# A change to a kernel

A Trainium2 kernel in raw Bass. Each change is traced through the code before it is run; then its result is given, and at the end why.

## The kernel

This version passes the check below. Parts that the changes do not touch are left out, as marked.

~~~python
import math
from contextlib import ExitStack
import numpy as np
import concourse.bass as bass
from concourse import mybir
F32 = mybir.dt.float32
BF16 = mybir.dt.bfloat16
I32 = mybir.dt.int32
ALU = mybir.AluOpType
ACT = mybir.ActivationFunctionType
AX = mybir.AxisListType
P = 128
T = 2048
E = 256
KT = E // P
NT = T // P
CH = 512
NC = T // CH
TPC = CH // P
H = 16
D0 = E // H
HP = H // KT
HID = 1024
HT = HID // P
# ... lines 25 to 28 left out
F_BANK, T_BANK = 4, 6
# ... lines 30 to 36 left out
class Steps:
# ... lines 38 to 45 left out
    def link(self, ins):
        self.mark(ins)
        self.sync()
def constants():
    f = np.float32
    c = {}
    i = np.arange(P)
    c["ident"] = np.eye(P, dtype=f)
    freq = (f(1.0 / 1024.0) ** np.linspace(0.0, 1.0, D0 // 4, dtype=f)).astype(f)
    freq = np.concatenate([freq, np.zeros(D0 // 4, f)])
    th = np.arange(T, dtype=f)[:, None] * freq[None, :]
    cos, sin = np.cos(th).astype(f), np.sin(th).astype(f)
    rope = np.stack([np.concatenate([cos, cos], 1), np.concatenate([sin, -sin], 1)])
    c["rope0"] = np.ascontiguousarray(rope.reshape(2, NT, P, D0).transpose(2, 0, 1, 3))
    start = 2.0 ** (-2.0 ** (-(math.log2(H) - 3)))
    slopes = np.array([start * start ** h for h in range(H)], dtype=f)
    r = np.exp(-slopes.astype(np.float64)).astype(f).astype(np.float64)
    diff = i[None, :] - i[:, None]
    c["dmask"] = np.where(diff[:, None, :] >= 0, r[None, :, None] ** np.maximum(diff, 0)[:, None, :], 0.0).astype(f)
    c["kdecay"] = (r[None, :] ** (P - 1.0 - i[:, None])).astype(f)
    heads = (np.arange(E) // D0).reshape(KT, P).T
    c["qdecay"] = (r[heads][:, :, None] ** (i[None, None, :] + 1.0)).astype(f)
    c["chunkdecay"] = (r[heads] ** float(P)).astype(f)
    c["headmask"] = (i[:, None] // D0 == np.arange(HP)[None, :]).astype(f)
    c["blockdiag"] = (i[:, None] // D0 == i[None, :] // D0).astype(f)
    neg = f(-1e30)
    c["mask_q"] = np.where(i[None, :] <= i[:, None], f(0), neg)
    c["mask_k"] = np.where(i[:, None] <= i[None, :], f(0), neg)
    ahead = i[None, :] - i[:, None] % WIN3
    seen = (ahead > 0) & (ahead <= WIN3)
    begun = seen & ((i[:, None] >= WIN3) | (i[None, :] >= WIN3))
    c["mask_w"] = np.where(np.stack([begun, seen], 1), f(0), neg).astype(f)
    h = np.ones((1, 1), f)
    while h.shape[0] < P:
        h = np.block([[h, h], [h, -h]])
# ... lines 81 to 88 stand in the diff
    rope = np.stack([np.concatenate([cos, cos], 1), np.concatenate([-sin, sin], 1)])
    c["rope3"] = np.ascontiguousarray(rope.reshape(2, NT, P, 64).transpose(2, 0, 1, 3))
    return c
def setup(nc, ctx):
# ... lines 93 to 101 left out
    k.X = sb("X", [P, NT, E])
    k.XT = sb("XT", [P, KT, T])
    k.ident = sb("ident", [P, P])
    k.identb = sb("identb", [P, P], BF16)
# ... lines 106 to 112 left out
    k.arena = sb("arena", [P, 43520])
    k.PS = ctx.enter_context(nc.psum_tensor("PS", [P, 8, CH], F32))
# ... lines 115 to 117 left out
    def view(off, shape, dt=F32):
# ... lines 119 to 121 left out
        per = 4 if dt in (F32, I32) else 2
        words = n * per // 4
# ... lines 124 to 142 left out
def tail_act(k, act, n, c, bank=T_BANK):
    act.wait_ge(k.tr_done, n + 1)
    act.activation(k.XT[:, :, CH * c:CH * (c + 1)], k.PS[:, bank:bank + 2, :], ACT.Copy).then_inc(k.xt_done, 1)
# ... lines 146 to 148 left out
def tail_sum(k, dve, n, c, row_scale=None, bank=F_BANK):
    dve.wait_ge(k.f_ready, n + 1)
    F = k.PS[:, bank:bank + 2, :].rearrange("p b (j e) -> p (b j) e", e=E)
    X = k.X[:, TPC * c:TPC * (c + 1), :]
    if row_scale is None:
        dve.tensor_tensor(k.R[:, :, :], F, X, ALU.add).then_inc(k.r_done, 1)
# ... lines 155 to 159 left out
def tail_stats(k, dve, st, n):
    dve.wait_ge(k.r_done, n + 1)
    for j in range(TPC):
        last = dve.bn_stats(k.stats[:, j, :], k.R[:, j, :])
    st.link(last)
    for j in range(TPC):
        last = dve.bn_aggr(k.mv[:, j, :], k.stats[:, j, :])
    st.link(last)
    dve.tensor_scalar(k.ve[:, :], k.mv[:, :, 1], LN_EPS, None, ALU.add).then_inc(k.ve_done, 1)
def tail_norm(k, dve, n, c):
    X = k.X[:, TPC * c:TPC * (c + 1), :]
    dve.wait_ge(k.rstd_done, n + 1)
    for j in range(TPC):
        last = dve.tensor_scalar(X[:, j, :], k.R[:, j, :], k.mv[:, j, 0:1], k.rstd[:, j:j + 1],
                                 ALU.subtract, ALU.mult)
    last.then_inc(k.xn_done, 1)
def tail_dve(k, dve, st, n, c, row_scale=None, bank=F_BANK):
# ... lines 177 to 184 left out
    def take(shape, dt=F32):
        nonlocal o
        n = 1
        for s in shape[1:]:
            n *= s
        ap = v(o, shape, dt)
        o += n * (4 if dt == F32 else 2) // 4
        return ap
# ... lines 193 to 202 left out
    a.wo = take([P, KT, E])
# ... lines 204 to 223 left out
    a.qb, a.sc, a.at = s("l0_q_blocks"), s("l0_scores"), s("l0_scores_decayed")
# ... lines 225 to 228 left out
def l0_sp(k, sp, I):
# ... lines 230 to 239 left out
    for dst, src in loads:
        sp.dma_start(dst, src).then_inc(a.ld, 16)
    a.nld = 16 * len(loads)
L0_LOADS = 16 * 13
def l0_pe(k, pe):
    a, PS = k.l0, k.PS
# ... lines 246 to 280 left out
    def scores(t):
        pe.wait_ge(a.qb, t + 1)
        for u in range(4):
            n = 4 * t + u
            if n >= 4:
                pe.wait_ge(a.at, n - 3)
            last = pe.matmul(PS[:, u, :], a.KTr[:, t, u // 2, :],
                             a.QB[:, t % 2, u // 2, 4 * (u % 2):4 * (u % 2) + 4, :], start=True, stop=True)
            last.then_inc(a.sc, 1)
# ... lines 290 to 292 left out
    def out(t):
# ... lines 294 to 300 left out
        for kt in range(KT):
            pe.matmul(O[:, kt, :], a.KV[:, kt, :], a.QD[:, t, kt, :], start=True, stop=False)
            pe.wait_ge(a.at, 4 * t + 2 * kt + 2)
# ... lines 304 to 339 left out
def l0_act(k, act, st):
    a, PS = k.l0, k.PS
# ... lines 342 to 344 left out
    for t in range(NT):
# ... lines 346 to 349 left out
        act.activation(a.VM[:, t, :, 1, D0:2 * D0], v4[:, :, 1, :], ACT.Copy).then_inc(a.v_ev, 1)
        act.wait_ge(a.qkT, t + 1)
        act.activation(a.QT[:, t, :, :], PS[:, 4 + t % 2, 0:E].rearrange("p (h i) -> p h i", h=KT), ACT.Copy)
        act.activation(a.KTr[:, t, :, :], PS[:, 4 + t % 2, E:2 * E].rearrange("p (h i) -> p h i", h=KT),
                       ACT.Copy).then_inc(a.kT_ev, 1)
    for t in range(NT):
        act.wait_ge(a.o, t + 1)
        O = PS[:, 4 + t % 2, 0:E].rearrange("p (h i) -> p h i", h=KT)
        act.activation(a.QT[:, t, :, :], O, ACT.Copy).then_inc(a.o_ev, 1)
# ... lines 359 to 363 left out
def l0_pool(k, pool, st):
# ... lines 365 to 371 left out
    for t in range(NT):
# ... lines 373 to 376 left out
        pool.tensor_tensor(a.QK[:, t % 2, :], a.QK[:, t % 2, :], a.T1[:, t % 2, :], ALU.add).then_inc(a.y, 1)
        pool.wait_ge(a.y, t + 1)
        pool.tensor_tensor(a.KD[:, t, :].rearrange("p (h d) -> p h d", h=H),
                           a.QK[:, t % 2, E:2 * E].rearrange("p (h d) -> p h d", h=H),
                           bc(a.kdecay, 2, D0), ALU.mult).then_inc(a.kd, 1)
    for t in range(NT):
        pool.wait_ge(a.kT_ev, t + 1)
        if t >= 2:
            pool.wait_ge(a.sc, 4 * (t - 1))
# ... lines 386 to 392 left out
def l0_dve(k, dve, st):
    a, PS = k.l0, k.PS
    dve.wait_ge(a.ld, L0_LOADS)
    for kt in range(KT):
        last = dve.tensor_scalar(a.wo[:, kt, :], a.wo[:, kt, :], a.rmsw[:, kt:kt + 1], None, ALU.mult)
# ... lines 398 to 402 left out
    for t in range(NT):
# ... lines 404 to 413 left out
        dve.tensor_tensor(q[:, :, half:D0], x[:, :, 0:half], bc(sin[:, half:D0], 1, 2 * H), ALU.mult).then_inc(a.rot, 1)
# ... lines 415 to 418 left out
    def decay_scores(t):
        for u in range(4):
            dve.wait_ge(a.sc, 4 * t + u + 1)
            if t >= 2 and u == 0:
                dve.wait_ge(a.o, t - 1)
            dve.tensor_tensor(a.AT[:, t % 2, 4 * u:4 * u + 4, :], PS[:, u, :].rearrange("p (h i) -> p h i", h=4),
                              a.dmask[:, 4 * u:4 * u + 4, :], ALU.mult).then_inc(a.at, 1)
# ... lines 426 to 438 left out
    dve.tensor_scalar(a.rs, PS[:, 7, 0:NT], 1.0 / E, 1e-5, ALU.mult, ALU.add).then_inc(a.rs_v, 1)
    dve.wait_ge(a.rs_p, 1)
    for c in range(NC):
        tail_dve(k, dve, st, c, c, row_scale=a.rs)
# ... lines 443 to 451 left out
def f_tile(k, j, bank=F_BANK):
    return k.PS[:, bank + j // 2, E * (j % 2):E * (j % 2) + E]
def add_bias(k, pool, s, bias, sem):
    for c in range(NC):
        pool.wait_ge(k.tr_done, NC * s + c + 1)
        X = k.X[:, TPC * c:TPC * (c + 1), :]
        pool.tensor_tensor(X, X, bc(bias, 1, TPC), ALU.add).then_inc(sem, 1)
# ... lines 459 to 473 left out
def l0f_pe(k, pe):
# ... lines 475 to 477 left out
        last = pe.matmul(k.PS[:, 0, 0:E], k.ones[:, :], a.abs[:, kt, :], start=kt == 0, stop=kt == KT - 1)
    last.then_inc(a.sum, 1)
    pe.wait_ge(a.bwd, 1)
    def main(c):
        pe.wait_ge(k.xt_done, NC + c + 1)
        for j in range(TPC):
            t = TPC * c + j
            for kt in range(KT):
                last = pe.matmul(f_tile(k, j), k.XT[:, kt, P * t:P * (t + 1)], a.bw[:, kt, :],
# ... lines 487 to 503 left out
def l0f_dve(k, dve, st):
    a = k.l0f
    dve.wait_ge(a.ld, 32)
    st.link(dve.tensor_scalar(a.bw, a.w, 0.0, 2.0, ALU.is_ge, ALU.mult))
    st.link(dve.tensor_scalar(a.bw, a.bw, -1.0, None, ALU.add))
    dve.wait_ge(a.sum, 1)
    st.link(dve.tensor_scalar(a.alpha, k.PS[:, 0, 0:E], 1.0 / E, None, ALU.mult))
    st.link(dve.tensor_tensor(a.bw, a.bw, bc(a.alpha, 1, KT), ALU.mult))
    st.link(dve.tensor_tensor(a.bw, a.bw, a.w, ALU.subtract))
    dve.tensor_tensor(a.bw, a.bw, a.w, ALU.add).then_inc(a.bwd, 1)
    for c in range(NC):
        dve.wait_ge(a.biased, c + 1)
        tail_dve(k, dve, st, NC + c, c)
PARTS = 6
SROWS = PARTS * D0
# ... lines 519 to 531 stand in the diff
        self.blocks = []
        self.units = []
        self.last_unit = []
        for i in range(NI1):
            c, g = i // 4, i % 4
            for j in range(TPC * (c + 1)):
# ... lines 538 to 554 stand in the diff
        self.units_at, self.mt_at, self.den_at, self.rdt_at, self.out_at, self.turn_at, self.sum_at = {}, {}, {}, {}, {}, {}, {}
        done = 0
        for n in self.steps:
            upto = self.units_by(n)
            self.units_at[n] = range(done, upto)
            done = upto
        for i in range(NI1):
            self.mt_at[self.first[i] - 4] = i
            if i < NI1 - 2:
                self.den_at[self.first[i + 1] + 1] = i
            self.rdt_at[self.first[i + 1] + 3] = i
        self.den_at[self.nb] = NI1 - 2
        self.den_at[self.nb + 1] = NI1 - 1
        self.rdt_at[self.nb + 2] = self.rdt_at.pop(self.first[NI1 - 1] + 3)
# ... lines 569 to 576 left out
        for n in self.steps:
# ... lines 578 to 586 left out
            if 0 <= n + 1 < self.nb:
                for r in range(G1):
# ... lines 589 to 593 left out
    def units_by(self, n):
        for i in range(NI1):
            end = self.first[i] - AHEAD1
            if n <= end:
                if i == 0:
                    return self.last_unit[0] + 1
                begin = self.first[i - 1] - AHEAD1
                size = self.last_unit[i] - self.last_unit[i - 1]
                return self.last_unit[i - 1] + 1 + size * (n - begin) // (end - begin)
        return len(self.units)
P1 = Plan1()
PREP1_AT = {-7: 2, -5: 3}
def l1_alloc(k):
# ... lines 607 to 609 left out
    def take(shape, dt=F32):
        nonlocal o
        n = 1
        for s in shape[1:]:
            n *= s
        ap = v(o, shape, dt)
        o += n * (4 if dt == F32 else 2) // 4
# ... lines 617 to 628 stand in the diff
    a.wo = take([P, H // 4, E])
    a.bias = take([P, E])
    a.mq = take([P, P])
    a.mk = take([P, P])
    a.mqb = take([P, P], BF16)
    a.mkb = take([P, P], BF16)
    a.denrow = take([P, G1])
# ... lines 636 to 653 stand in the diff
    a.rx, a.an, a.biased = s("l1_sum_inverse_spread"), s("l1_heads_normed"), s("l1_x_biased")
L1_LOADS = 16 * 8
def l1_sp(k, sp, I):
    a = k.l1
    sp.wait_ge(k.xt_done, 2 * NC)
    w = lambda n: I[n].rearrange("(t p) e -> p t e", p=P)
    for dst, src in [(a.w[:, :, 0:E], w("L1_attn_Wq")), (a.w[:, :, E:QK1], w("L1_attn_Wk")),
# ... lines 661 to 680 stand in the diff
        if i >= 1:
# ... lines 682 to 697 stand in the diff
    b = 4 * min(c, 1)
    if c == 0:
        pe.wait_ge(a.ld, L1_LOADS)
        pe.wait_ge(k.xt_done, 2 * NC + 1)
    else:
        pe.wait_ge(k.xt_done, 3 * NC)
    if c >= 2:
        pe.wait_ge(a.res, c)
# ... lines 706 to 710 left out
    if c >= 2:
        pe.wait_ge(a.ev, 2 * c)
    for j in range(TPC):
        t = TPC * c + j
        for kt in range(KT):
            last = pe.matmul(PS[:, b + 3, D0 * t:D0 * (t + 1)], k.XT[:, kt, P * t:P * (t + 1)], a.w[:, kt, QK1:],
                             start=kt == 0, stop=kt == KT - 1)
    last.then_inc(a.prj, 1)
def l1_high(k, act, c):
# ... lines 720 to 752 stand in the diff
        pe.wait_ge(a.mp, i + 1)
        if x >= 3:
            pe.wait_ge(a.e2, x - 2)
        for t in range(TPC):
            last = pe.transpose(PSb[0:MROWS * G1, 4 + x % 3, P * t:P * (t + 1)],
                                a.Mp[:, i % 2, t, :, :].rearrange("p a h -> p (a h)"), k.identb[:, :])
        last.then_inc(a.s2, 1)
    def score(n, r):
        i, j, lo = P1.blocks[n]
        c, g = i // 4, i % 4
# ... lines 763 to 768 stand in the diff
        rows = SROWS + MROWS
        last = pe.matmul(PS[:, b, lo:CH], a.KS[0:rows, P * j:P * (j + 1)], a.QS[0:rows, G1 * g + r, CH * c + lo:CH * (c + 1)],
                         start=True, stop=j < TPC * c)
        if j >= TPC * c:
            last = pe.matmul(PS[:, b, lo:lo + P], k.identb[:, :], a.mkb, start=False, stop=True)
        last.then_inc(a.s2, 1)
    def value(n):
# ... lines 776 to 779 left out
        pe.wait_ge(a.e2, P1.score_ring[n, G1 - 1] + 1)
        for r in range(G1):
# ... lines 782 to 784 left out
    def sums(i):
        x = P1.den_ring[i]
        pe.wait_ge(a.ot, i + 1)
        if i >= NI1 - 2:
            b = T1_BANK + i - (NI1 - 2)
            pe.wait_ge(k.xt_done, 4 * NC - 1)
        else:
            b = 2 * (x % 2)
            if x >= 2:
                pe.wait_ge(a.m1, x - 1)
        for t in range(TPC):
            last = pe.matmul(PS[:, b, G1 * t:G1 * (t + 1)], a.OT[:, i % 2, P * t:P * (t + 1)], a.denrow, start=True, stop=True)
# ... lines 797 to 806 left out
    def out(c, j):
        t = TPC * c + j
        if j == 0:
            pe.wait_ge(a.an, 4 * (c + 1))
            pe.wait_ge(k.r_done, NC * 2 + c)
        if t == 0:
# ... lines 813 to 819 stand in the diff
        units = list(P1.units_at[n])
        half = (len(units) + 1) // 2
        scored = 0 <= n + 1 < P1.nb
        if n in P1.mt_at:
            if n < 0:
                pe.wait_ge(a.res, NC)
                pe.wait_ge(a.ev, 2 * NC)
# ... lines 827 to 829 left out
        for u in units[:half]:
# ... lines 831 to 837 left out
        for u in units[half:]:
# ... lines 839 to 854 left out
def l1_act(k, act, st):
    a, PS = k.l1, k.PS
    PSb = PS[:, :, :].bitcast(BF16)
    act.wait_ge(a.z, 1)
    def split(c):
        if c >= 1:
            l1_high(k, act, c)
        act.wait_ge(a.prj, 2 * c + 2)
# ... lines 863 to 869 stand in the diff
        if i >= 2:
            act.wait_ge(a.mrow, 16 * (i - 1))
        act.activation(a.MT[0:MROWS * G1, i % 2, :], PSb[0:MROWS * G1, 4 + x % 3, 0:CH], ACT.Copy).then_inc(a.e2, 1)
# ... lines 873 to 880 stand in the diff
            x = P1.score_ring[n, r]
            act.wait_ge(a.s2, x + 1)
            act.activation(a.PB[:, n % 3, r, lo:CH], PS[:, 4 + x % 3, lo:CH], ACT.Exp, scale=D0 ** -0.5).then_inc(a.e2, 1)
    def values_out(i):
        act.wait_ge(a.pv, P1.first[i + 1])
        if i >= 2:
            act.wait_ge(a.an, i - 1)
        act.activation(a.OT[:, i % 2, :], PS[:, 7, :], ACT.Copy).then_inc(a.ot, 1)
    def inverse_out(i):
        x = P1.rdt_ring[i]
        act.wait_ge(a.s2, x + 1)
        act.activation(a.RD[:, i % 2, :], PS[:, 4 + x % 3, :], ACT.Copy).then_inc(a.e2, 1)
    split(0)
    split(1)
    for n in P1.steps:
        if n in PREP1_AT:
            split(PREP1_AT[n])
        if n in P1.mt_at:
            maxima_rows(P1.mt_at[n])
        if 0 <= n + 1 < P1.nb:
            exps(n + 1)
        if n + 1 in P1.first[1:]:
            values_out(P1.first.index(n + 1) - 1)
# ... lines 904 to 908 left out
def l1_pool(k, pool, st):
    a = k.l1
    pool.memset(a.VX[:, :, D0:D0 + 1], 1.0)
    st.link(pool.memset(a.VX[:, :, D0 + 1:32], 0.0))
    pool.memset(a.wo, 0.0).then_inc(a.z, 1)
    pool.wait_ge(a.ld, L1_LOADS)
    pool.tensor_copy(a.mqb, a.mq).then_inc(a.z, 1)
# ... lines 916 to 925 stand in the diff
        part = lambda p: a.Mp[:, i % 2, :, p, :]
        st.link(pool.tensor_copy(part(0), nm))
        st.link(pool.tensor_tensor(a.Mr, nm, part(0), ALU.subtract))
        st.link(pool.tensor_copy(part(1), a.Mr))
        pool.tensor_tensor(part(2), a.Mr, part(1), ALU.subtract).then_inc(a.mp, 1)
    def spread(i):
        pool.wait_ge(a.m1, P1.den_ring[i] + 1)
        if i >= 2:
            pool.wait_ge(a.s2, P1.rdt_ring[i - 2] + 1)
        pool.tensor_copy(a.RX[:, i % 2, :, :, :], bc(a.RT[:, i % 2, :, :], 3, 32)).then_inc(a.rx, 1)
    def normed(i):
# ... lines 937 to 945 stand in the diff
        if n in P1.den_at:
            spread(P1.den_at[n])
        if n in P1.rdt_at:
            normed(P1.rdt_at[n])
        if n in P1.sum_at:
            tail_pool(k, pool, st, 2 * NC + P1.sum_at[n])
# ... lines 952 to 990 stand in the diff
        b = 2 * (x % 2) if i < NI1 - 2 else T1_BANK + i - (NI1 - 2)
        if i >= 2:
            dve.wait_ge(a.rx, i - 1)
        dve.reciprocal(a.RT[:, i % 2, :, :], PS[:, b, 0:TPC * G1].rearrange("p (t r) -> p t r", t=TPC)).then_inc(a.m1, 1)
    split(0)
    split(1)
# ... lines 997 to 1003 stand in the diff
        if n in P1.den_at:
            inverse(P1.den_at[n])
        if n in P1.sum_at:
            c = P1.sum_at[n]
            dve.wait_ge(a.biased, c + 1)
            tail_dve(k, dve, st, 2 * NC + c, c, bank=F1_BANK)
    dve.wait_ge(a.biased, NC)
    tail_dve(k, dve, st, 3 * NC - 1, NC - 1, bank=F1_BANK)
def glu_alloc(k, a, name, o):
    a.h = k.view(o, [P, 2, HT, CH])
    a.sil = k.view(o + 2 * HT * CH, [P, 2, CH])
# ... lines 1015 to 1017 left out
def glu_pe(k, pe, a, s, down_ready):
    PS = k.PS
    def up(c):
        pe.wait_ge(k.xt_done, NC * s + c + 1)
        for it in range(HT):
            n = HT * c + it
# ... lines 1024 to 1035 left out
    def main(c):
        if c + 1 < NC:
            up(c + 1)
        else:
            pe.wait_ge(a.h_s, HT * NC)
        if c == 0:
            down_ready()
        for j in range(TPC):
            for it in range(HT):
                last = pe.matmul(f_tile(k, j), a.h[:, c % 2, it, P * j:P * (j + 1)], a.down[:, it, :],
                                 start=it == 0, stop=it == HT - 1)
# ... lines 1047 to 1049 left out
def glu_act(k, act, a, s):
    for c in range(NC):
        for it in range(HT):
            n = HT * c + it
# ... lines 1054 to 1061 left out
def glu_dve(k, dve, st, a, s):
    def hidden(c):
        for it in range(HT):
            n = HT * c + it
# ... lines 1066 to 1071 left out
    for c in range(NC):
        if c + 1 < NC:
            hidden(c + 1)
        tail_dve(k, dve, st, NC * s + c, c)
def l1f_alloc(k):
    k.l1f = a = Names()
    v = k.view
    a.raw = v(0, [P, 2, KT, HID])
    a.rawd = v(4096, [P, HT, E])
    a.sc = v(6144, [P, 2, HID])
    a.scd = v(8192, [P, E])
    a.su = v(8448, [P, KT])
    a.sud = v(8450, [P, HT])
    a.had = v(8464, [P, P])
    a.bf = v(8704, [P, 2, KT, HID])
    a.up, a.gate = v(12800, [P, KT, HID]), v(14848, [P, KT, HID])
    a.bfd = v(16896, [P, HT, E])
    a.down = v(18944, [P, HT, E])
    glu_alloc(k, a, "l1f", 21000)
    a.ld = k.sem("l1f_ld")
    a.bf_s = k.sem("l1f_bf_s")
    a.bfd_s = k.sem("l1f_bfd_s")
    a.hmm = k.sem("l1f_hmm")
    a.hev = k.sem("l1f_hev")
    a.w = k.sem("l1f_w")
    a.wd = k.sem("l1f_wd")
    a.su_s = k.sem("l1f_su_s")
def l1f_sp(k, sp, I):
# ... lines 1100 to 1102 left out
    for dst, src in [(a.raw[:, 0, :, :], r(I["L1_ffn_W_up"])), (a.raw[:, 1, :, :], r(I["L1_ffn_W_gate"])),
                     (a.rawd, r(I["L1_ffn_W_down"])),
                     (a.sc, I["L1_ffn_Wscale_ug"].rearrange("(a i) -> a i", a=2).partition_broadcast(P)),
                     (a.scd, I["L1_ffn_Wscale_dp"].partition_broadcast(P)), (a.su, I["L1_ffn_SU_ug"]),
                     (a.sud, I["L1_ffn_SU_dp"]), (a.had, I["hadamard"])]:
        sp.dma_start(dst, src).then_inc(a.ld, 16)
def l1f_pe(k, pe):
    a, PS = k.l1f, k.PS
    pe.wait_ge(a.ld, 16 * 8)
    for m in range(2):
        pe.wait_ge(a.bf_s, m + 1)
        for n in range(4):
# ... lines 1115 to 1117 left out
            pe.matmul(PS[:, n, :], a.had, a.bf[:, m, n // 2, CH * (n % 2):CH * (n % 2) + CH],
                      start=True, stop=True).then_inc(a.hmm, 1)
    pe.wait_ge(a.bfd_s, 1)
    for n in range(4):
        pe.wait_ge(a.hev, 4 + n + 1)
        pe.matmul(PS[:, n, :], a.had, a.bfd[:, 2 * n:2 * n + 2, :], start=True, stop=True).then_inc(a.hmm, 1)
# ... lines 1124 to 1127 left out
def l1f_pool(k, pool, st):
# ... lines 1129 to 1131 left out
    src, dst = a.rawd, a.bfd
    for m in (4, 2, 1):
# ... lines 1134 to 1140 left out
        src, dst = dst, src
# ... lines 1142 to 1144 left out
def l1f_dve(k, dve, st):
    a, PS = k.l1f, k.PS
    dve.wait_ge(a.ld, 16 * 8)
    for m in range(2):
        dve.tensor_tensor(a.bf[:, m, 0, :], a.raw[:, m, 0, :], a.raw[:, m, 1, :], ALU.add)
        dve.tensor_tensor(a.bf[:, m, 1, :], a.raw[:, m, 0, :], a.raw[:, m, 1, :], ALU.subtract).then_inc(a.bf_s, 1)
    dve.tensor_scalar(a.su, a.su, 1.0 / math.sqrt(E), None, ALU.mult)
    st.link(dve.tensor_scalar(a.sud, a.sud, 1.0 / math.sqrt(HID), None, ALU.mult))
    for m, w in enumerate((a.up, a.gate)):
        for n in range(4):
            dve.wait_ge(a.hmm, 4 * m + n + 1)
            cols = slice(CH * (n % 2), CH * (n % 2) + CH)
# ... lines 1157 to 1168 left out
    def take(shape, dt=F32):
        nonlocal o
        n = 1
        for s in shape[1:]:
            n *= s
        ap = k.view(o, shape, dt)
        o += n
        return ap
# ... lines 1177 to 1202 left out
def l2_sp(k, sp, I):
# ... lines 1204 to 1206 left out
    for dst, src in [(a.wu, r(I["L2_attn_Wu"])), (a.wv, r(I["L2_attn_Wv"])), (a.wg1, r(I["L2_attn_Wg1"])),
# ... lines 1208 to 1210 left out
        sp.dma_start(dst, src).then_inc(a.ld, 16)
def l2_pe(k, pe):
    a, PS = k.l2, k.PS
    pe.wait_ge(a.ld, 16 * 10)
    def front(c):
        pe.wait_ge(k.xt_done, NC * 4 + c + 1)
        X = lambda kt: k.XT[:, kt, CH * c:CH * (c + 1)]
# ... lines 1218 to 1254 left out
    a, PS = k.l2, k.PS
# ... lines 1256 to 1281 left out
def l2_dve(k, dve, st):
    a, PS = k.l2, k.PS
    dve.wait_ge(a.ld, 16 * 10)
    def front(c):
        for r in range(KT):
# ... lines 1287 to 1290 left out
            dve.scalar_tensor_tensor(a.UG, PS[:, 2, :], a.bu[:, r:r + 1], g, ALU.add, ALU.mult).then_inc(a.u_s, 1)
# ... lines 1292 to 1295 left out
            dve.scalar_tensor_tensor(a.VG, PS[:, 3, :], a.bv[:, r:r + 1], g, ALU.add, ALU.mult).then_inc(a.v_s, 1)
# ... lines 1297 to 1326 left out
    a.sc = v(5 * n, [P, 2, n], BF16)
# ... lines 1328 to 1337 left out
    a.down = a.q[:, 1, :].rearrange("p (t e) -> p t e", t=HT)
# ... lines 1339 to 1351 left out
def l2f_sp(k, sp, I):
# ... lines 1353 to 1356 left out
    sp.dma_start(a.w[:, 1, :].rearrange("p (t e) -> p t e", t=HT), r(I["L2_ffn_W_proj"])).then_inc(a.ld, 16)
    sp.wait_ge(k.xt_done, NC * 6)
    sp.dma_start(a.g64, I["group64"]).then_inc(a.ld, 16)
def l2f_pe(k, pe):
    a, PS = k.l2f, k.PS
# ... lines 1362 to 1380 left out
    def main(c):
        if c + 1 < NC:
            up(c + 1)
        else:
            pe.wait_ge(a.h_s, HT * NC)
# ... lines 1386 to 1400 left out
def l2f_act(k, act, st):
    a = k.l2f
    act.wait_ge(a.ld, 48)
    for m in range(2):
        act.activation(a.wb[:, m, :], a.w[:, m, :], ACT.Copy).then_inc(a.wb_s, 1)
# ... lines 1406 to 1418 left out
def l2f_pool(k, pool, st):
    a = k.l2f
    def squares(c):
        if c >= 2:
            pool.wait_ge(a.ssq, c - 1)
        for it in range(HT):
            pool.wait_ge(a.h_s, HT * c + it + 1)
# ... lines 1426 to 1432 left out
        pool.tensor_scalar(a.sq[:, 0:1], a.sq[:, 0:1], 1.0, 0.0, ALU.mult, ALU.add).then_inc(a.acc_s, 1)
# ... lines 1434 to 1442 left out
def l2f_dve(k, dve, st):
    a, PS = k.l2f, k.PS
    dve.wait_ge(a.ld, 48)
    def ternary(m):
# ... lines 1447 to 1458 left out
        dve.tensor_tensor(a.q[:, m, :], a.thr, a.w[:, m, :], ALU.add).then_inc(a.w_s, 1)
# ... lines 1460 to 1488 left out
    def take(shape, dt=F32):
        nonlocal o
        n = 1
        for s in shape[1:]:
            n *= s
        ap = k.view(o, shape, dt)
        o += n * (2 if dt == BF16 else 4) // 4
        return ap
    a.W12 = take([P, H, E])
    a.qc = take([P, T])
    a.KT = take([P, WIN3 + T])
# ... lines 1500 to 1510 left out
    a.rq, a.NM, a.L, a.ES, a.Z = (take([P, NT, H]) for _ in range(5))
# ... lines 1512 to 1539 left out
    a.s, a.nm, a.z_s, a.e, a.es = s("l3_scores"), s("l3_shift"), s("l3_sink_shifted"), s("l3_exps"), s("l3_sink_exps")
    a.lr, a.pn, a.pt, a.pt_ev = s("l3_sum_inverse"), s("l3_probs"), s("l3_probs_transposed"), s("l3_probs_t_evacuated")
    a.o, a.o_ev, a.at_used = s("l3_values"), s("l3_values_evacuated"), s("l3_heads_projected")
def l3_sp(k, sp, I):
# ... lines 1544 to 1555 left out
    for dst, src in loads:
        sp.dma_start(dst, src).then_inc(a.ld, 16)
# ... lines 1558 to 1566 left out
def l3_uses():
    use6, use7, at = 0, 0, {}
# ... lines 1569 to 1571 left out
        at[key] = (use6, use7)
# ... lines 1573 to 1604 left out
def l3_pe(k, pe):
    a, PS = k.l3, k.PS
# ... lines 1607 to 1626 left out
    def keys(c):
# ... lines 1628 to 1646 left out
    def project(t, r):
        pe.wait_ge(a.b6, L3_USES["qc", t // TPC][0])
        side_free(("project", t, r))
        cols = slice(CH * r, CH * (r + 1))
        for b, rows in ((6, slice(0, QC3)), (7, slice(QC3, P))):
# ... lines 1652 to 1669 left out
        S = PS[:, n % 2, :].rearrange("p (i n) -> p i n", i=G3)
# ... lines 1671 to 1706 left out
    pe.wait_ge(a.w12_ev, H // 2)
# ... lines 1708 to 1746 left out
def l3_act(k, act, st):
    a, PS = k.l3, k.PS
# ... lines 1749 to 1753 left out
    def keys_in(c):
# ... lines 1755 to 1759 left out
        act.activation(a.V[:, TPC * c:TPC * c + 2, :], kv[:, 0:2, D3:], ACT.Copy).then_inc(a.b6, 1)
        act.activation(a.V[:, TPC * c + 2:TPC * c + 4, :], kv[:, 2:4, D3:], ACT.Copy).then_inc(a.b7, 1)
    def compressed(c):
        act.wait_ge(a.qc_mm, c + 1)
        act.activation(a.qc[:, CH * c:CH * (c + 1)], PS[:, 6, :], ACT.Copy).then_inc(a.b6, 1)
# ... lines 1765 to 1769 left out
    def keys_out(c):
        act.wait_ge(a.k_tr, c + 1)
        act.activation(a.KT[:, WIN3 + CH * c:WIN3 + CH * (c + 1)], PS[:, 7, :], ACT.Copy, scale=a.wkq).then_inc(a.b7, 1)
    def projected(t, r):
# ... lines 1774 to 1776 left out
        for b, sem in ((6, a.b6), (7, a.b7)):
            h = 8 * (b - 6) + 4 * r
            act.activation(a.Q[:, t % 2, h:h + 4, :], PS[:, b, :].rearrange("p (h d) -> p h d", h=4), ACT.Copy).then_inc(sem, 1)
# ... lines 1780 to 1784 left out
    def turned(t, half, b, sem):
# ... lines 1786 to 1789 left out
        act.activation(a.QT[:, t % 2, h:h + 4, :], PS[:, b, :].rearrange("p (h i) -> p h i", h=4), ACT.Copy).then_inc(sem, 1)
    def exps(n):
        t, g = n // GT3, n % GT3
        act.wait_ge(a.nm, n + 1)
        if n >= 3:
            act.wait_ge(a.pt, n - 2)
        S = PS[:, n % 2, :].rearrange("p (i n) -> p i n", i=G3)
# ... lines 1797 to 1803 left out
    def probs_out(n):
# ... lines 1805 to 1807 left out
        act.activation(a.PT[:, n % 2, :, :], PS[:, 2, :].rearrange("p (i q) -> p i q", i=G3), ACT.Copy).then_inc(a.pt_ev, 1)
# ... lines 1809 to 1847 left out
def l3_pool(k, pool, st):
# ... lines 1849 to 1857 left out
    pool.tensor_scalar(a.wkq, a.wkq, D3 ** -0.5, 0.0, ALU.mult, ALU.add).then_inc(a.prep, 1)
    def keys_add(c):
        pool.wait_ge(a.k_rot, c + 1)
        pool.tensor_tensor(a.Kb[:, :, 0:ROT], a.T1k, a.T2k, ALU.add).then_inc(a.k_add, 1)
# ... lines 1862 to 1865 left out
    def add(t):
        pool.wait_ge(a.q_rot, t + 1)
        pool.tensor_tensor(a.Q[:, t % 2, :, 0:ROT], a.T1, a.T2, ALU.add).then_inc(a.q_add, 1)
    def rms(t):
        pool.wait_ge(a.q_ms, t + 1)
        pool.tensor_tensor(a.rq[:, t, :], a.rq[:, t, :], k.mhalf[:, 0:H], ALU.pow).then_inc(a.q_rs, 1)
    def sink_shift(n):
        t, hs = n // GT3, slice(G3 * (n % GT3), G3 * (n % GT3) + G3)
        pool.wait_ge(a.nm, n + 1)
        pool.tensor_tensor(a.Z[:, t, hs], a.NM[:, t, hs], a.sink[:, hs], ALU.add).then_inc(a.z_s, 1)
# ... lines 1876 to 1901 left out
def l3_dve(k, dve, st):
    a, PS = k.l3, k.PS
# ... lines 1904 to 1917 left out
    def keys_ms(c):
# ... lines 1919 to 1921 left out
        dve.tensor_scalar(a.rk[:, tiles], a.rk[:, tiles], 1.0 / D3, 1e-6, ALU.mult, ALU.add).then_inc(a.k_ms, 1)
# ... lines 1923 to 1933 left out
    def queries_ms(t):
        dve.wait_ge(a.q_sq, t + 1)
        st.link(dve.tensor_reduce(a.rq[:, t, :], a.SQ, AX.X, ALU.add))
        dve.tensor_scalar(a.rq[:, t, :], a.rq[:, t, :], 1.0 / D3, 1e-6, ALU.mult, ALU.add).then_inc(a.q_ms, 1)
# ... lines 1938 to 1942 left out
    def maxima(n):
        t, hs = n // GT3, slice(G3 * (n % GT3), G3 * (n % GT3) + G3)
        dve.wait_ge(a.s, n + 1)
        S = PS[:, n % 2, :].rearrange("p (i n) -> p i n", i=G3)
# ... lines 1947 to 1950 left out
        dve.scalar_tensor_tensor(a.NM[:, t, hs], a.NM[:, t, hs], -1.0, a.nsink[:, hs], ALU.mult, ALU.min).then_inc(a.nm, 1)
# ... lines 1952 to 1973 left out
        last = n >= NG3
# ... lines 1975 to 2006 left out
    a.sc = v(6144, [P, 2, HID])
    a.scd = v(8192, [P, E])
    a.up, a.gate = v(8704, [P, KT, HID]), v(10752, [P, KT, HID])
    a.down = v(12800, [P, HT, E])
# ... lines 2011 to 2014 left out
def l3f_sp(k, sp, I):
# ... lines 2016 to 2018 left out
    for dst, src in [(a.ri[:, 1, :, :], r(I["L3_ffn_gate_w"])), (a.ri[:, 0, :, :], r(I["L3_ffn_up_w"])),
# ... lines 2020 to 2022 left out
        sp.dma_start(dst, src).then_inc(a.ld, 16)
# ... lines 2024 to 2033 left out
def l3f_dve(k, dve, st):
    a = k.l3f
    dve.wait_ge(a.ld, 16 * 6)
    for m, w in ((1, a.gate), (0, a.up)):
        dve.scalar_tensor_tensor(w, a.ri[:, m, :, :], -128.0, bc(a.sc[:, m, :], 1, KT), ALU.add, ALU.mult).then_inc(a.w, 1)
    dve.scalar_tensor_tensor(a.down, a.rd, -128.0, bc(a.scd, 1, HT), ALU.add, ALU.mult).then_inc(a.w, 1)
# ... lines 2040 to 2060 left out
def cols(v):
    return np.ascontiguousarray(np.reshape(v, (-1, P)).T)
def host_inputs(inputs):
    d = {n: np.ascontiguousarray(inputs[n]) for n in DATA}
    for n in COLS:
        d[n] = cols(inputs[n])
    for n in TRANSPOSED:
        d[n] = np.ascontiguousarray(np.transpose(inputs[n]))
    d["L2_attn_conv_w"] = np.ascontiguousarray(np.reshape(inputs["L2_attn_conv_w"], (KT, P, 3)).transpose(1, 0, 2))
    w1 = np.reshape(inputs["L3_attn_out_w1"], (4, CH, KT, P))
# ... lines 2071 to 2077 stand in the diff
    with ExitStack() as ctx:
        k = setup(nc, ctx)
        L = LAYERS[:upto]
        for l in L:
# ... lines 2082 to 2085 left out
        def _(sp):
            for l in L:
                l[2](k, sp, I)
            for c in range(NC):
                sp.wait_ge(k.xn_done, NC * (len(L) - 1) + c + 1)
                sp.dma_start(out[0, CH * c:CH * (c + 1), :].rearrange("(j p) e -> p j e", p=P),
                             k.X[:, TPC * c:TPC * (c + 1), :]).then_inc(stored, 16)
# ... lines 2093 to 2112 left out
def kernel(**inputs):
# ... lines 2114 to 2117 left out
    I = {n[3:]: nc.dram_tensor(n, a.shape, mybir.dt.from_np(a.dtype), kind="ExternalInput").ap()
         for n, a in arrays.items()}
    out = nc.dram_tensor("out", (1, T, E), F32, kind="ExternalOutput").ap()
    build(nc, I, out)
    done = run_bass_kernel_spmd(nc, [arrays], core_ids=[0])
    return done.results[0]["out"]
~~~

## The check

Each version is built for the chip and then run in the instruction-level simulator with its race detector on. The run must end, and the outputs must be finite and agree with the reference within bounds. A version can fail by a data race, a semaphore race, a deadlock, NaN or inf, wrong values, a read of memory that it has not written, or a refusal by the build. The simulator fills memory that was never written with NaN and refuses most reads of bytes that still belong to an earlier tile.

## Change 1, to the kernel above

~~~diff
--- before.py
+++ after.py
@@ -81,8 +81,9 @@
     c["hadamard"] = h.astype(f)
     c["group64"] = (i[:, None] // 64 == i[None, :] // 64).astype(f)
     c["denrow"] = (i[:, None] == 32 * np.arange(4)[None, :] + D0).astype(f)
-    p = np.where(i < SROWS, i % PARTS, -1)
-    c["krow"] = np.stack([(p >= 0) & (p < 3), (i >= SROWS) & (i < SROWS + MROWS), (p == 3) | (p == 4), p == 5], 1).astype(f)
+    first, p = i < PACK, np.where(i < SROWS, i % 3, -1)
+    high, mid = np.where(first, (p == 0) | (p == 1), p == 0), np.where(first, p == 2, p == 1)
+    c["krow"] = np.stack([high, (i >= SROWS) & (i < SROWS + MROWS), mid, ~first & (p == 2)], 1).astype(f)
     inv = (1.0 / 10000.0 ** (np.arange(0, 64, 2, dtype=f) / f(64))).astype(f)
     ang = np.arange(T, dtype=f)[:, None] * inv[None, :]
     cos, sin = np.cos(ang).astype(f), np.sin(ang).astype(f)
@@ -519,13 +520,14 @@
 MROWS = 3
 QK1 = E + P
 QKV1 = QK1 + D0
-SPLIT_DMAS = 12
+PACK = 3 * D0
+ODD = 64
+HALF_DMAS = 6
 G1 = 4
 NI1 = NC * (H // G1)
 AHEAD1 = 7
 F1_BANK = 0
 T1_BANK = 2
-ROWS_OF_HIGH, ROWS_OF_MID, ROWS_OF_LOW = (0, 3, 5), (1, 4), (2,)
 class Plan1:
     def __init__(self):
         self.first = [0]
@@ -538,17 +540,9 @@
                 self.blocks.append((i, j, P * max(0, j - TPC * c)))
             self.first.append(len(self.blocks))
             for t in range(TPC):
-                n = P * (t + 1)
-                for h in range(0, G1, 2):
-                    if c == 0:
-                        self.units.append((i, t, h, 2, 0, 1, n))
-                    if c == 1:
-                        self.units += [(i, t, h, 1, 0, 2, n), (i, t, h + 1, 1, 0, 2, n)]
-                    if c == 2:
-                        self.units += [(i, t, h, 1, 0, 2, CH), (i, t, h + 1, 1, 0, 2, CH), (i, t, h, 2, 2, 1, n)]
-                    if c == 3:
-                        self.units += [(i, t, h, 1, 0, 2, CH), (i, t, h, 1, 2, 2, n),
-                                       (i, t, h + 1, 1, 0, 2, CH), (i, t, h + 1, 1, 2, 2, n)]
+                for pair in range(G1 // 2):
+                    for kc in range(c + 1):
+                        self.units.append((i, t, pair, kc, P * (t + 1) if kc == c else CH))
             self.last_unit.append(len(self.units) - 1)
         self.nb = len(self.blocks)
         self.steps = range(-AHEAD1, self.nb + 4)
@@ -617,12 +611,11 @@
         return ap
     a.QS = take([P, H, T], BF16)
     a.KS = take([P, T], BF16)
+    a.QO = take([P, H // 2, T], BF16)
+    a.KO = take([P, T], BF16)
     a.VX = take([P, NT, 32])
-    a.AN = take([P, H // 4, T])
+    first_parts = o
     a.PB = take([P, 3, 4, CH])
-    parts_at = o - 21 * CH
-    a.hb, a.mb, a.lb = (v(parts_at + 6 * CH * i, [P, NC, 3, CH], BF16) for i in range(3))
-    a.r1 = v(parts_at + 18 * CH, [P, 3, CH])
     a.OT = take([P, 2, CH])
     a.RD = take([P, 2, CH])
     a.w = take([P, KT, QKV1])
@@ -636,18 +629,27 @@
     a.krow = take([P, 4])
     a.kpart = take([P, 2, CH], BF16)
     a.NM = take([P, 2, TPC, G1])
-    a.MA = take([P, 2, 2, TPC, G1])
+    a.MA = take([P, 2, NC, TPC, G1])
     a.Mr = take([P, TPC, G1])
     a.Mp = take([P, 2, TPC, MROWS, G1], BF16)
     a.MT = take([P, 2, CH], BF16)
     a.RT = take([P, 2, TPC, G1])
     a.RX = take([P, 2, TPC, G1, 32])
     assert o <= 41000, o
+    last_parts = o
+    words = v(0, [P, H, T // 2])
+    first = v(o, [P, H // 4, 2, CH // 2])
+    later = [words[:, 0:H // 2, CH // 2 * c:CH // 2 * (c + 1)].rearrange("p (g u) n -> p g u n", u=2) for c in range(NC - 1)]
+    a.AN = [first] + later
+    in_arena = lambda at: [v(at + 3 * CH // 2 * i, [P, 3, CH], BF16) for i in range(3)]
+    in_stack = lambda c: [a.QS[:, 3 * i:3 * i + 3, CH * c:CH * (c + 1)] for i in range(3)]
+    a.hb, a.mb, a.lb = zip(in_arena(first_parts), in_stack(2), in_stack(3), in_arena(last_parts))
+    a.r1 = words[:, 9:15, CH // 2 * 3:CH // 2 * 4]
     s = k.sem
     a.ld, a.ldo, a.z = s("l1_weights_loaded"), s("l1_wo_loaded"), s("l1_buffers_set")
     a.prj, a.ev = s("l1_projected"), s("l1_high_and_v_evacuated")
     a.res, a.mid, a.low = s("l1_residual"), s("l1_middle_part"), s("l1_low_part")
-    a.stack = [s("l1_even_parts_stacked"), s("l1_odd_parts_stacked")]
+    a.first_half, a.odd, a.second_half = s("l1_first_rows_stacked"), s("l1_odd_heads_moved"), s("l1_other_rows_stacked")
     a.s1, a.m1, a.nm, a.mp = s("l1_maxima_scores"), s("l1_maxima_bank_drained"), s("l1_maxima"), s("l1_maxima_parts")
     a.mrow = s("l1_maxima_rows")
     a.s2, a.e2, a.pv, a.ot = s("l1_scores"), s("l1_scores_bank_drained"), s("l1_values"), s("l1_values_evacuated")
@@ -661,20 +663,32 @@
                      (a.w[:, :, QK1:QKV1], w("L1_attn_Wv")), (a.bias, I["L1_attn_bo"].partition_broadcast(P)),
                      (a.mq, I["mask_q"]), (a.mk, I["mask_k"]), (a.denrow, I["denrow"]), (a.krow, I["krow"])]:
         sp.dma_start(dst, src).then_inc(a.ld, 16)
-    def stack(c, part, rows):
-        for p in rows:
-            for m in range(KT):
-                sp.dma_start(a.QS[p:SROWS:PARTS, HP * m:HP * (m + 1), CH * c:CH * (c + 1)],
-                             part[:, c, m, :]).then_inc(a.stack[c % 2], 16)
-    def stack_chunk(c):
-        sp.wait_ge(a.ev, 2 * c + 1)
+    def stack(c, part, p, done):
+        first = p // PACK * PACK
+        for m in range(KT):
+            sp.dma_start(a.QS[p:first + PACK:3, HP * m:HP * (m + 1), CH * c:CH * (c + 1)], part[c][:, m, :]).then_inc(done, 16)
+    def first_rows(c):
         if c >= 2:
-            sp.wait_ge(a.stack[c % 2], 16 * SPLIT_DMAS)
-        stack(c, a.hb, ROWS_OF_HIGH)
-        sp.wait_ge(a.mid, c + 1)
-        stack(c, a.mb, ROWS_OF_MID)
+            sp.wait_ge(a.second_half, 16 * HALF_DMAS * (c - 1))
         sp.wait_ge(a.low, 2 * c + 1)
-        stack(c, a.lb, ROWS_OF_LOW)
+        if c == 3:
+            sp.wait_ge(a.low, 2 * c + 2)
+        stack(c, a.hb, 0, a.first_half)
+        stack(c, a.hb, 2, a.first_half)
+        stack(c, a.mb, 1, a.first_half)
+        sp.wait_ge(a.first_half, 16 * HALF_DMAS * (c + 1))
+        if c >= 1:
+            sp.wait_ge(a.odd, 16 * 2 * c)
+        cols = slice(CH * c, CH * (c + 1))
+        sp.dma_start(a.QO[ODD:ODD + PACK, :, cols], a.QS[0:PACK, 1:H:2, cols]).then_inc(a.odd, 16)
+        sp.wait_ge(a.low, 2 * c + 2)
+        sp.dma_start(a.KO[ODD:ODD + PACK, cols], a.KS[0:PACK, cols]).then_inc(a.odd, 16)
+    def other_rows(c):
+        if c >= 1:
+            sp.wait_ge(a.second_half, 16 * HALF_DMAS * c)
+        stack(c, a.hb, PACK + 2, a.second_half)
+        stack(c, a.mb, PACK + 1, a.second_half)
+        stack(c, a.lb, PACK, a.second_half)
     def maxima_rows(i):
         c, g = i // 4, i % 4
         sp.wait_ge(a.e2, P1.mt_ring[i] + 1)
@@ -682,16 +696,22 @@
             sp.wait_ge(a.mrow, 16 * i)
         sp.dma_start(a.QS[SROWS:SROWS + MROWS, G1 * g:G1 * (g + 1), CH * c:CH * (c + 1)],
                      a.MT[0:MROWS * G1, i % 2, :]).then_inc(a.mrow, 16)
-    stack_chunk(0)
-    stack_chunk(1)
-    stack_chunk(2)
+    first_rows(0)
+    other_rows(0)
+    first_rows(1)
     maxima_rows(0)
-    stack_chunk(3)
+    other_rows(1)
+    maxima_rows(1)
+    first_rows(2)
+    other_rows(2)
+    maxima_rows(2)
+    first_rows(3)
+    other_rows(3)
     sp.wait_ge(a.z, 1)
     wo = I["L1_attn_Wo"].rearrange("(g r d) e -> r d g e", r=4, d=D0)
     for r in range(4):
         sp.dma_start(a.wo[32 * r:32 * r + D0, :, :], wo[r]).then_inc(a.ldo, 16)
-    for i in range(1, NI1):
+    for i in range(3, NI1):
         maxima_rows(i)
 def l1_project(k, pe, c):
     a, PS = k.l1, k.PS
@@ -720,33 +740,32 @@
     a = k.l1
     b = 4 * min(c, 1)
     act.wait_ge(a.prj, 2 * c + 1)
-    act.activation(a.hb[:, c, :, :], k.PS[:, b:b + 3, :], ACT.Copy).then_inc(a.ev, 1)
+    act.activation(a.hb[c], k.PS[:, b:b + 3, :], ACT.Copy).then_inc(a.ev, 1)
 def l1_pe(k, pe):
     a, PS = k.l1, k.PS
     PSb = PS[:, :, :].bitcast(BF16)
-    flat = PS[:, :, :].rearrange("p b n -> p (b n)")
     l1_project(k, pe, 1)
     pe.wait_ge(a.res, 1)
     pe.wait_ge(a.ev, 2)
     pe.wait_ge(a.z, 3)
     def unit(u):
-        i, t, h0, nh, kc0, nkc, n = P1.units[u]
+        i, t, pair, kc, n = P1.units[u]
         c, g = i // 4, i % 4
         x = P1.unit_ring[u]
         if u == 0 or P1.units[u - 1][0] // 4 != c:
-            pe.wait_ge(a.stack[c % 2], 16 * SPLIT_DMAS * (c // 2 + 1))
-            pe.wait_ge(a.low, 2 * c + 2)
+            pe.wait_ge(a.first_half, 16 * HALF_DMAS * (c + 1))
+            pe.wait_ge(a.odd, 16 * 2 * (c + 1))
         if x >= 2:
             pe.wait_ge(a.m1, x - 1)
-        for e in range(nh):
-            q = a.QS[0:SROWS, G1 * g + h0 + e, CH * c + P * t:CH * c + P * (t + 1)]
-            for b in range(nkc):
-                kc = kc0 + b
-                o = 2 * CH * (x % 2) + CH * (nkc * e + b)
-                w = n if kc == c else CH
-                last = pe.matmul(flat[:, o:o + w], q, a.KS[0:SROWS, CH * kc:CH * kc + w], start=True, stop=kc < c)
-            if kc == c:
-                last = pe.matmul(flat[:, o + n - P:o + n], k.identb[:, :], a.mqb, start=False, stop=True)
+        b = 2 * (x % 2)
+        h = G1 * g + 2 * pair
+        at = slice(CH * c + P * t, CH * c + P * (t + 1))
+        keys = slice(CH * kc, CH * kc + n)
+        pe.matmul(PS[:, b, 0:n], a.QS[0:PACK, h, at], a.KS[0:PACK, keys], start=True, stop=kc < c)
+        last = pe.matmul(PS[:, b + 1, 0:n], a.QO[ODD:ODD + PACK, h // 2, at], a.KO[ODD:ODD + PACK, keys], start=True, stop=kc < c)
+        if kc == c:
+            for e in range(2):
+                last = pe.matmul(PS[:, b + e, n - P:n], k.identb[:, :], a.mqb, start=False, stop=True)
         last.then_inc(a.s1, 1)
     def turn_maxima(i):
         x = P1.mt_ring[i]
@@ -763,6 +782,7 @@
         x = P1.score_ring[n, r]
         if n == P1.first[i] and r == 0:
             pe.wait_ge(a.mrow, 16 * (i + 1))
+            pe.wait_ge(a.second_half, 16 * HALF_DMAS * (c + 1))
         if x >= 3:
             pe.wait_ge(a.e2, x - 2)
         b = 4 + x % 3
@@ -813,7 +833,7 @@
             pe.wait_ge(a.ldo, 16 * 4)
             pe.wait_ge(a.m1, P1.unit_ring[P1.last_unit[-1]] + 1)
         for g in range(4):
-            last = pe.matmul(f_tile(k, j, F1_BANK), a.AN[:, g, P * t:P * (t + 1)], a.wo[:, g, :], start=g == 0, stop=g == 3)
+            last = pe.matmul(f_tile(k, j, F1_BANK), a.AN[c][:, g, j // 2, P * (j % 2):P * (j % 2 + 1)], a.wo[:, g, :], start=g == 0, stop=g == 3)
         if j == TPC - 1:
             last.then_inc(k.f_ready, 1)
     for n in P1.steps:
@@ -863,7 +883,7 @@
         act.activation(a.VX[:, TPC * c:TPC * (c + 1), 0:D0],
                        PS[:, 4 * min(c, 1) + 3, TPC * D0 * c:TPC * D0 * (c + 1)].rearrange("p (j d) -> p j d", d=D0), ACT.Copy).then_inc(a.ev, 1)
         act.wait_ge(a.res, c + 1)
-        act.activation(a.mb[:, c, :, :], a.r1, ACT.Copy).then_inc(a.mid, 1)
+        act.activation(a.mb[c].rearrange("p m (u n) -> p m u n", u=2), a.r1.rearrange("p (m u) n -> p m u n", u=2), ACT.Copy).then_inc(a.mid, 1)
     def maxima_rows(i):
         x = P1.mt_ring[i]
         act.wait_ge(a.s2, x + 1)
@@ -873,8 +893,8 @@
     def exps(n):
         i, j, lo = P1.blocks[n]
         if n == 0:
-            for par in range(2):
-                act.wait_ge(a.stack[par], 16 * SPLIT_DMAS * 2)
+            act.wait_ge(a.first_half, 16 * HALF_DMAS)
+            act.wait_ge(a.second_half, 16 * HALF_DMAS)
         if n >= 3:
             act.wait_ge(a.pv, n - 2)
         for r in range(G1):
@@ -916,10 +936,10 @@
     pool.tensor_copy(a.mkb, a.mk).then_inc(a.z, 1)
     add_bias(k, pool, 2, a.bias, a.biased)
     def parts(i):
-        if i // 4 < 2:
+        if i < 4:
             pool.wait_ge(a.m1, P1.unit_ring[P1.last_unit[i]] + 1)
         else:
-            pool.wait_ge(a.nm, i - 7)
+            pool.wait_ge(a.nm, i - 3)
         if i >= 2:
             pool.wait_ge(a.s2, P1.mt_ring[i - 2] + 1)
         nm = a.NM[:, i % 2, :, :]
@@ -937,9 +957,10 @@
         c, g = i // 4, i % 4
         pool.wait_ge(a.e2, P1.rdt_ring[i] + 1)
         if i == 0:
-            for par in range(2):
-                pool.wait_ge(a.stack[par], 16 * SPLIT_DMAS * 2)
-        pool.tensor_tensor(a.AN[:, g, CH * c:CH * (c + 1)], a.OT[:, i % 2, :], a.RD[:, i % 2, :], ALU.mult).then_inc(a.an, 1)
+            pool.wait_ge(a.first_half, 16 * HALF_DMAS * NC)
+            pool.wait_ge(a.second_half, 16 * HALF_DMAS * NC)
+        halves = lambda ap: ap.rearrange("p (u n) -> p u n", u=2)
+        pool.tensor_tensor(a.AN[c][:, g, :, :], halves(a.OT[:, i % 2, :]), halves(a.RD[:, i % 2, :]), ALU.mult).then_inc(a.an, 1)
     for n in P1.steps:
         if n in P1.mt_at:
             parts(P1.mt_at[n])
@@ -952,39 +973,38 @@
     tail_pool(k, pool, st, 3 * NC - 1)
 def l1_dve(k, dve, st):
     a, PS = k.l1, k.PS
-    flat = PS[:, :, :].rearrange("p b n -> p (b n)")
     def split(c):
         b = 4 * min(c, 1)
         dve.wait_ge(a.ev, 2 * c + 1)
         if c >= 1:
             dve.wait_ge(a.mid, c)
             dve.wait_ge(a.low, 2 * c)
-        dve.tensor_tensor(a.r1, PS[:, b:b + 3, :], a.hb[:, c, :, :], ALU.subtract).then_inc(a.res, 1)
+        wide = lambda ap: ap.rearrange("p m (u n) -> p m u n", u=2)
+        r1 = a.r1.rearrange("p (m u) n -> p m u n", u=2)
+        dve.tensor_tensor(r1, wide(PS[:, b:b + 3, :]), wide(a.hb[c]), ALU.subtract).then_inc(a.res, 1)
         dve.wait_ge(a.mid, c + 1)
-        dve.tensor_tensor(a.lb[:, c, :, :], a.r1, a.mb[:, c, :, :], ALU.subtract).then_inc(a.low, 1)
-        st.link(dve.tensor_scalar(a.kpart[:, 0, :], a.hb[:, c, 2, :], a.krow[:, 0:1], a.krow[:, 1:2], ALU.mult, ALU.add))
-        st.link(dve.scalar_tensor_tensor(a.kpart[:, 1, :], a.mb[:, c, 2, :], a.krow[:, 2:3], a.kpart[:, 0, :],
+        dve.tensor_tensor(wide(a.lb[c]), r1, wide(a.mb[c]), ALU.subtract).then_inc(a.low, 1)
+        st.link(dve.tensor_scalar(a.kpart[:, 0, :], a.hb[c][:, 2, :], a.krow[:, 0:1], a.krow[:, 1:2], ALU.mult, ALU.add))
+        st.link(dve.scalar_tensor_tensor(a.kpart[:, 1, :], a.mb[c][:, 2, :], a.krow[:, 2:3], a.kpart[:, 0, :],
                                          ALU.mult, ALU.add))
         dve.wait_ge(a.low, 2 * c + 1)
-        dve.scalar_tensor_tensor(a.KS[:, CH * c:CH * (c + 1)], a.lb[:, c, 2, :], a.krow[:, 3:4], a.kpart[:, 1, :],
+        dve.scalar_tensor_tensor(a.KS[:, CH * c:CH * (c + 1)], a.lb[c][:, 2, :], a.krow[:, 3:4], a.kpart[:, 1, :],
                                  ALU.mult, ALU.add).then_inc(a.low, 1)
     def unit(u):
-        i, t, h0, nh, kc0, nkc, n = P1.units[u]
+        i, t, pair, kc, n = P1.units[u]
         c = i // 4
         x = P1.unit_ring[u]
         dve.wait_ge(a.s1, x + 1)
         if i >= 2 and P1.units[u - 1][0] != i:
             dve.wait_ge(a.mp, i - 1)
-        o = 2 * CH * (x % 2)
-        dst = a.NM[:, i % 2, t, h0:h0 + nh] if c < 2 else a.MA[:, i % 2, kc0 // 2, t, h0:h0 + nh]
-        if nh == 2:
-            src = flat[:, o:o + 2 * CH].rearrange("p (h n) -> p h n", h=2)[:, :, 0:n]
-        else:
-            src = flat[:, o:o + CH * (nkc - 1) + n]
-        dve.tensor_reduce(dst, src, AX.X, ALU.max, negate=True).then_inc(a.m1, 1)
+        b = 2 * (x % 2)
+        heads = slice(2 * pair, 2 * pair + 2)
+        dst = a.NM[:, i % 2, t, heads] if c == 0 else a.MA[:, i % 2, kc, t, heads]
+        dve.tensor_reduce(dst, PS[:, b:b + 2, 0:n], AX.X, ALU.max, negate=True).then_inc(a.m1, 1)
     def combine(i):
         dve.wait_ge(a.m1, P1.unit_ring[P1.last_unit[i]] + 1)
-        dve.tensor_tensor(a.NM[:, i % 2, :, :], a.MA[:, i % 2, 0, :, :], a.MA[:, i % 2, 1, :, :], ALU.min).then_inc(a.nm, 1)
+        seen = a.MA[:, i % 2, 0:i // 4 + 1, :, :].rearrange("p n t r -> p t r n")
+        dve.tensor_reduce(a.NM[:, i % 2, :, :], seen, AX.X, ALU.min).then_inc(a.nm, 1)
     def inverse(i):
         x = P1.den_ring[i]
         dve.wait_ge(a.s1, x + 1)
@@ -997,7 +1017,7 @@
     for n in P1.steps:
         for u in P1.units_at[n]:
             unit(u)
-            if u in P1.last_unit and P1.units[u][0] >= 8:
+            if u in P1.last_unit and P1.units[u][0] >= 4:
                 combine(P1.units[u][0])
         if n in PREP1_AT:
             split(PREP1_AT[n])
@@ -2071,7 +2091,7 @@
     d["L3_attn_out_w1"] = np.ascontiguousarray(w1.transpose(3, 2, 0, 1))
     wq = np.reshape(inputs["L1_attn_Wq"], (E, KT, HP, D0))
     d["L1_attn_Wq"] = np.ascontiguousarray(wq.transpose(0, 1, 3, 2)).reshape(E, E)
-    d["L1_attn_Wk"] = np.ascontiguousarray(np.pad(np.repeat(inputs["L1_attn_Wk"], PARTS, axis=1), ((0, 0), (0, P - SROWS))))
+    d["L1_attn_Wk"] = np.ascontiguousarray(np.pad(np.tile(np.repeat(inputs["L1_attn_Wk"], 3, axis=1), (1, 2)), ((0, 0), (0, P - SROWS))))
     d.update(constants())
     return d
 def build(nc, I, out, upto=8):
~~~

### Trace

1. The hunks, in order.
- `constants`: `krow` is rebuilt around `PACK`.
- Constants: PACK = 48, ODD = 64, HALF_DMAS = 6.
- `Plan1`: a unit is now (i, t, pair, kc, n).
- `l1_alloc`: QO and KO are added and MA grows. AN[1..3], the parts of chunks 1 and 2, and r1 are laid over QS. The parts of chunk 0 lie over PB. AN[0] and the parts of chunk 3 start at `last_parts`.
- Semaphores: `first_half`, `odd` and `second_half` replace `stack`.
- `l1_sp`: `first_rows` and `other_rows` replace `stack_chunk`, and the order changes.
- `l1_high`: writes `a.hb[c]`.
- PE: `unit` uses two banks, `score` waits on `second_half`, and `out` reads `AN[c]`.
- ACT: the `mb` write and the waits in `exps`.
- Pool: `parts` and `normed`.
- DVE: `split`, `unit`, `combine`, and combine's threshold.
- Host: Wk is repeated 3 times and tiled twice.

2. Row algebra. QS rows 0, 1, 2 mod 3 below 48 hold hb, mb, hb; KS there holds high, high, mid. Rows 48, 49, 50 hold lb, mb, hb against high, mid, low. All six products are present. `tile(repeat(Wk, 3), 2)` puts dimension d at rows 3d..3d+2 and again at 48+3d. `PACK // PACK * PACK` gives 48, so slice 50:96:3 has 16 rows. Rows 96..98 get 1 from `krow` column 1. The values agree.

3. Space, in words, taking the first `take` at 0 as `words = v(0, ...)` requires (the line that sets `o` is left out). QS 16384, KS 17408, QO 25600, KO 26624, VX 27136 = `first_parts`, PB 33280, OT and RD 35328, w 36128, wo 37152, bias 37408, masks 37792, denrow 37796, krow 37800, kpart 38312, NM 38344, MA 38472, Mr 38488, Mp 38536, MT 39048, RT 39080, RX 40104. The assertion at 41000 holds. AN[0] ends at 42152 and the chunk 3 parts at 42408, below 43520. These two overlap each other: does `normed` overwrite live parts? It first waits for 16 * 6 * 4 on both half semaphores, which covers the DMA reads of chunk 3.

4. PE units. For i = 0: x = 0, b = 0, the even head goes to bank 0 from partitions 0..47, and the odd head to bank 1 from partitions 64..111. Operand starts 0 and 64 are legal, and both operands of the second matmul start at 64. The identity matmul accumulates on top in each bank when kc == c, with `stop=kc < c` leaving the group open. The reduce reads two banks and gives two maxima. For c = 3, kc runs 0..3 into MA[.., kc, ..], and `combine` reduces exactly i//4+1 = 4 of them by min. `parts` waits `nm` ≥ i-3, so 1 for i = 4. The three products kept for the maxima only shift the exponent, and the same shift appears in numerator and denominator.

5. Who writes QO and KO before the unit reads them? `first_rows(c)` waits `first_half` ≥ 96(c+1), then copies QO; it waits `low` ≥ 2c+2, then copies KO. `unit` waits `odd` ≥ 32(c+1), so both have landed.

6. Chunk 0 parts over PB. Does the first exp overwrite hb[0] while it is read? `exps` at n == 0 waits 96 on each half semaphore, which covers twelve stack DMAs. The DVE reads end with `low` = 2, which SP requires before the KO copy that PE waits on through `odd`. Ordered.

7. AN[1] lies on QS chunk 0, heads 0..7. `normed(4)` waits for the `e2` of the inverse of i = 4. That follows the chunk 0 scores on PE and ACT, so the old chunk is finished. AN[2] and AN[3] follow the same pattern with chunks 1 and 2. When the next layer's loads enter words 0.. of the arena is in left-out lines of `l1f_sp`, so nothing is concluded there.

8. Parts of chunk 1 over QS chunk 2. `in_stack(2)` makes hb[1] = QS[:, 0:3, 1024:1536], mb[1] heads 3..5, lb[1] heads 6..8. Their readers are DVE (ending at `low` = 4), the six DMAs of `first_rows(1)` and the six DMAs of `other_rows(1)`. The next writer of these bytes is `first_rows(2)`, which fills rows 0..47 of all 16 heads in columns 1024..1535. The `low` ≥ 5 wait covers DVE. The wait on `first_half` ≥ 192 inside `first_rows(1)` covers the first six DMAs.

9. What covers `other_rows(1)`? The counts by hand:
- `other_rows(0)` issues six DMAs, so `second_half` reaches 96.
- `other_rows(1)` waits `16 * HALF_DMAS * c` = 96, then issues six more. Their completion would show as 192.
- `maxima_rows(1)` waits `e2` and `mrow` ≥ 16.
- `first_rows(2)` waits `sp.wait_ge(a.second_half, 16 * HALF_DMAS * (c - 1))` = 96.
That last wait was already met before `other_rows(1)` issued anything, so it orders nothing about those reads.

10. Could another wait order them indirectly? `low` ≥ 5 comes from DVE `split(2)`, which depends on `ev`, `mid` and `low` only. The `e2` in `maxima_rows(1)` comes from ACT. ACT has waited `second_half` ≥ 96 in `exps(0)`, not 192, and PE at that point asks 96 * (0+1) for chunk 0. The first printed wait for 192 on another engine is the chunk 1 score, at block first[4] = 16. The i = 1 maxima are turned at step first[1]-4 = 0, before that. SP itself waits for 192 only in `other_rows(2)`, after `first_rows(2)` has issued its writes. No printed line supplies the edge.

11. Could queue order suffice? Both sets are issued by SP. The Trainium skill's DMA page says nothing orders DMAs across the 16 engines, and that the completion semaphore is the ordering an author has. The source rows of hb[1] on partitions 0..47 and the destination rows 0..47 are spread over engines independently. So the read of `part[1][:, m, :]` and the write of `a.QS[p:first + PACK:3, ..., 1024:1536]` share bytes (partitions 0..47, heads 0, 1, 3, 4, 6 and 7) with nothing between them.

12. The last trip shows the same: hb[2], mb[2] and lb[2] lie in QS chunk 3. `first_rows(3)` waits 96 * 2 = 192, while completion of `other_rows(2)` needs 288. `maxima_rows(2)` between them waits for no such count.

13. Deadlock check: maxima 0 to 2 are turned at steps -4, 0 and 4, while `first_rows(2)` and `first_rows(3)` need splits at -7 and -5. Chunk 2 units start near step first[7]-7 = 33. No cycle shows.

14. Weighing. The arithmetic, the space and the operand rules hold where printed. The unordered pair, `other_rows(1)` reading its parts against `first_rows(2)` overwriting them, exists on every schedule because no edge is present, and it recurs one chunk later. A race detector would be expected to report it before any value comparison. Wrong values would follow only if the timing actually collided. The forecast is a data race in QS between DMAs.

Verdict before the run: it fails with a data race (chance of passing: 6 in 100).

### Result

The version failed with a data race.

~~~text
RaceCondition: Single-core race (core 0)
WRITE(arena) without proper synchronization with prior op READ(arena) that updates l1_other_rows_stacked to 112, but this WRITE only waited on l1_other_rows_stacked >= 96. Both are SDMA packets (numbered per (queue, engine) ring, over the whole run, in the order their producers registered them): prior is packets on HWDGE queue of SP (qSPDynamicHW) engines 0,1,2,3,4,5,6,7,8,9,10,11,12,13,14,15 (#50 on engine 0); current is packets on HWDGE queue of SP (qSPDynamicHW) engines 0,1,2,3,4,5,6,7,8,9,10,11,12,13,14,15 (#57 on engine 0): the two DMAs spray these bytes over their engines differently (or [cut]
Prior Instruction I-112 :  SP DMACopy wait:S[l1_other_rows_stacked]>=96 out=[dt.bfloat16@arena_set+4352512:[[261120, 16], [2048, 8], [1, 512]]] in=[dt.bfloat16@arena_set+1024:[[87040, 128], [1, 1], [1, 512]]] queue=qSPDynamicHW mode=Copy oob_is_err=True cce_op=AluOpType.bypass single_packet=False ant_dge_precooked=False  update:S[l1_other_rows_stacked]+=16
Current Instruction I-123 :  SP DMACopy wait:S[l1_low_part]>=5 out=[dt.bfloat16@arena_set+1024:[[261120, 16], [2048, 8], [1, 512]]] in=[dt.bfloat16@arena_set+1536:[[87040, 128], [1, 1], [1, 512]]] queue=qSPDynamicHW mode=Copy oob_is_err=True cce_op=AluOpType.bypass single_packet=False ant_dge_precooked=False  update:S[l1_first_rows_stacked]+=16
~~~

## Why change 1 failed

Another version passed the same check. Against the failing version (the hunks that bear on the fault; 2 others are left out):

~~~diff
--- before.py
+++ after.py
@@ -669,12 +669,13 @@
             sp.dma_start(a.QS[p:first + PACK:3, HP * m:HP * (m + 1), CH * c:CH * (c + 1)], part[c][:, m, :]).then_inc(done, 16)
     def first_rows(c):
         if c >= 2:
-            sp.wait_ge(a.second_half, 16 * HALF_DMAS * (c - 1))
-        sp.wait_ge(a.low, 2 * c + 1)
+            sp.wait_ge(a.second_half, 16 * HALF_DMAS * c)
         if c == 3:
             sp.wait_ge(a.low, 2 * c + 2)
+        sp.wait_ge(a.ev, 2 * c + 1)
         stack(c, a.hb, 0, a.first_half)
         stack(c, a.hb, 2, a.first_half)
+        sp.wait_ge(a.mid, c + 1)
         stack(c, a.mb, 1, a.first_half)
         sp.wait_ge(a.first_half, 16 * HALF_DMAS * (c + 1))
         if c >= 1:
~~~

In `first_rows`, `sp.wait_ge(a.second_half, 16 * HALF_DMAS * (c - 1))` gives 96 for c = 2. `other_rows(0)` alone reaches 96, and `other_rows(1)` itself waits for 96 before issuing six more DMAs.

I-112 is the first of those six: it reads `a.hb[1]` at element 1024 of the arena, writes row 50 onward, and would raise the semaphore to 112. `in_stack(2)` placed that buffer in QS chunk 2. I-123 is the first DMA of `first_rows(2)`; it writes rows 0, 3, ... of the same chunk, also from element 1024. Its `low` ≥ 5 comes from DVE and says nothing about SP's earlier reads.

In the kernel before the change the parts lay outside QS, in the space of the end of AN and of PB (`parts_at = o - 21 * CH`, of which PB is 12 * CH), so stacking never overwrote its own sources.

The repair's `16 * HALF_DMAS * c` waits for 192 at c = 2 and 288 at c = 3, hence for all of `other_rows(c - 1)`. This is a real edge, so it cures the fault. The `ev` and `mid` waits, which replace the wait for `low` ≥ 2c + 1, do not bear on this pair.

The deciding rule is in the Trainium skill's DMA page: nothing orders DMAs across the 16 engines; the completion semaphore does. The message adds that the two DMAs spray these bytes differently. A chip could therefore read overwritten parts (not run).

The trace in hindsight. The forecast was right. Step 9 decided it: 96 was already met before `other_rows(1)` issued, and the message's 112 against 96 confirms it. Steps 10 and 11 closed the indirect edges and queue order.

One claim is false. Step 10: "SP itself waits for 192 only in `other_rows(2)`". `first_rows(3)` also waits 96 * 2 = 192, as step 12 says; `other_rows(2)` is merely the first to do so, so the finding stands.

The other numbers recount correctly, including 40104, 42408, first[4] = 16 and step 33. Step 12's recurrence, 192 against 288, follows from the code but was not reported; the passing version waits 288 there. Step 7 left the next layer's loads open because lines of `l1f_sp` are left out; this result does not settle that.

To carry over. When DMA source buffers are moved into the region that later DMAs of the same queue fill, recount the completion semaphore for the last reader of each buffer. A threshold already met before those reads were issued orders nothing.
